# A change to a kernel

A Trainium2 kernel in raw Bass. Each change is traced through the code before it is run; then its result is given, and at the end why.

## The inputs

From the reference program:

~~~python
kernel_name = 'mk_sandwich_d1_jaxref_r4_f94bd4'
~~~

The reference program's inputs, by name, type and shape:

~~~text
L0_attn_hidden_states: float32 [4, 1024, 256]
L0_attn_Wq: float32 [256, 256]
L0_attn_Wk: float32 [256, 256]
L0_attn_Wv: float32 [256, 256]
L0_attn_Wb: float32 [4, 256]
L0_attn_conv_q: float32 [256, 4]
L0_attn_conv_k: float32 [256, 4]
L0_attn_conv_v: float32 [256, 4]
L0_attn_fir_s: float32 [4, 64, 3]
L0_attn_fir_m: float32 [4, 64, 15]
L0_attn_fir_l: float32 [4, 64, 63]
L0_attn_gate_w: float32 [4, 5, 256]
L0_attn_gate_b: float32 [4, 5]
L0_attn_log_temp: float32 [4, 1]
L0_attn_eps_param: float32 [4, 1]
L0_attn_norm_w: float32 [64]
L0_attn_Wo: float32 [256, 256]
L0_ffn_W_r: float32 [256, 256]
L0_ffn_W_k: float32 [256, 256]
L0_ffn_W_v: float32 [256, 256]
L0_ffn_mu_r: float32 [256]
L0_ffn_mu_k: float32 [256]
~~~

## The kernel

This version passes the check below. Parts that the changes do not touch are left out, as marked.

~~~python
from contextlib import ExitStack
import concourse.bass as bass
from concourse import mybir
F32 = mybir.dt.float32
ALU = mybir.AluOpType
ACT = mybir.ActivationFunctionType
AX = mybir.AxisListType.X
P = 128
B, L, D, H = 4, 1024, 256, 4
DK = D // H
C = 64
N = L // C
HALVES = D // P
PAIRS = H // 2
U = PAIRS * B
G4 = B
BLK = B * N
TAPS = 4
PAD = TAPS - 1
LP = L + PAD
NG = 6
MS0 = 48
ROWS = 2 * P - C
LEAD = 8
RING = LEAD + 1
GROUP = 4
GROUPS = N // GROUP
HALF = C // 2
KQ = ("k0", "k1", "q0", "q1")
# ... lines 30 to 36 left out
EPS, L2EPS = 1e-5, 1e-6
G_SHIFTED, G_STEPS = 5, 11
C_R, C_ID, C_UP, C_ONE = 0, 64, 192, 256
NONE = 4
NCONST = C_ONE + NONE
NSMALL = 3 * HALVES * TAPS + 2 * HALVES + 1 + PAIRS * 5 + 2 * PAIRS
def build(nc, x, out, wgate, consts, smalls, wq, wk, wv, wo, wr, wfk, wfv, fl, fms):
    ctx = ExitStack()
    with ctx:
# ... lines 46 to 49 left out
        xnT_dram = nc.dram_tensor("xnT_scratch", (P, HALVES, B, LP), F32, kind="Internal").ap()
        v_dram = nc.dram_tensor("v_scratch", (N, P, U, DK), F32, kind="Internal").ap()
        g_dram = nc.dram_tensor("gram_scratch", (N, P, U * C), F32, kind="Internal").ap()
        y_dram = nc.dram_tensor("solved_scratch", (GROUPS, P, HALF * HALF), F32, kind="Internal").ap()
        beta_dram = nc.dram_tensor("beta_scratch", (GROUPS, P, HALF), F32, kind="Internal").ap()
# ... lines 55 to 58 left out
        ones = cst[:, C_ONE:C_ONE + NONE]
        w = {k: sb("w_" + k, [P, HALVES, D]) for k in ("q", "k", "v", "o", "r", "fk", "fv")}
        w_gate = sb("w_gate", [P, HALVES, H * NG])
        small = sb("small", [P, NSMALL])
        conv_w = small[:, 0:24].rearrange("p (i h k) -> p i h k", i=3, h=HALVES)
# ... lines 64 to 68 left out
        neg_half = sb("neg_half", [P, U])
        powers = sb("powers", [P, 2, U])
# ... lines 71 to 90 left out
        M_TILES = L // P
        SA = 2 * M_TILES * D + HALVES * LP + HALVES * (C + L) + N * PAIRS * DK
# ... lines 93 to 96 left out
        xnT = carve(seq, sa, HALVES, LP)
        vT = carve(seq, sa, HALVES, C + L)
        vb = carve(seq, sa, N, PAIRS, DK)
        sc = [0]
        dx, xr, xk, rl, ka = (carve(seq, sc, HALVES, B * C) for _ in range(5))
        x1 = carve(seq, sc, 2, 2, D)
        G_blk, Y_blk, Y_tok, W_u = carve(seq, sc, HALF, HALF), carve(seq, sc, HALF, HALF), carve(seq, sc, 2 * U, C), carve(seq, sc, 2 * U, C)
        G_off, Q_off = carve(seq, sc, 2 * U, HALF), carve(seq, sc, U, HALF)
        prod = carve(seq, sc, HALF * HALF // 4)
        ssel = carve(seq, sc, RING, 2, U)
        beta_at = sc[0]
        beta_T = carve(seq, sc, PAIRS, P)
        beta_blk = carve(seq, sc, GROUPS, HALF)
        d2_blk = carve(seq, sc, 1, HALF)
        sf = [0]
        fprod = carve(seq, sf, 2 * FPAIRS, 2 * ROW)
        fsum = carve(seq, sf, 2 * FPAIRS, P)
        fgate = carve(seq, sf, PAIRS, 2 * ROW)
        assert sf[0] <= beta_at
        Y_tok4 = Y_tok.rearrange("p (s u) k -> p s u k", s=2)
        W_u4 = W_u.rearrange("p (s u) k -> p s u k", s=2)
        G_off4 = G_off.rearrange("p (s u) k -> p s u k", s=2)
        stats_a = sb("stats_a", [P, M_TILES, 6])
        mv_a = sb("mv_a", [P, M_TILES, 2])
        ve_a = sb("ve_a", [P, M_TILES])
        rs_a = sb("rs_a", [P, M_TILES])
        cva = sb("cva", [P, 2, 256])
        ac = [0]
# ... lines 125 to 131 stand in the diff
        qs, oms, ro = (take(1, U) for _ in range(3))
        xf = take(HALVES, B, C + 1)
        bn, mv, ve, rs = take(3, 2, 6), take(3, 2, 2), take(3, 2), take(3, 2)
        assert ac[0] <= A_V + A_T and sc[0] <= SA
        G_tok4 = G_tok.rearrange("p (s u) k -> p s u k", s=2)
        kq5 = kq.rearrange("p (s u) i t -> p s u i t", s=RING)
        atT4 = atT.rearrange("p (s u) t -> p s u t", s=RING)
        xwin4 = xwin.rearrange("p (s h) b t -> p s h b t", s=2)
        bank = [ctx.enter_context(nc.psum_tensor(f"bank{i}", [P, 512], F32)) for i in range(8)]
        s = {n: sem(n) for n in (
            "consts_in", "weights_in", "half_set", "pads_set",
            "xa_in", "a_stats", "a_rs", "a_normed", "a_xT", "a_xT_out", "a_xT_stored", "a_proj",
            "a_tap", "a_conv", "a_vT", "a_win", "a_win_out", "a_vb", "a_vb_stored", "a_gate",
            "a_gate_out",
# ... lines 146 to 153 stand in the diff
            "ymm", "st1", "r1", "t1", "x1", "st2", "r2", "xn2", "xT", "halo", "xf", "dx", "mix_r", "mix_k",
            "rmm", "kmm", "th", "rl", "ka", "vmm", "f2", "st3", "r3", "t3", "y_out", "stored")}
        block = ctx.enter_context(nc.Block())
        x4 = x.rearrange("b (n t) c -> b n t c", t=C)
        out4 = out.rearrange("b (n t) c -> b n t c", t=C)
        UPPER = [slice(0, 32), slice(64, 96)]
        HH = [slice(0, 64), slice(64, 128)]
        N_W = 7 + 1 + 1
        def grp(g):
            return slice(G4 * g, G4 * g + G4)
        def slot_of(n):
            return n % RING
        def group_first(n):
            g, last = divmod(n + LEAD, GROUP)
            return g if last == GROUP - 1 and g < GROUPS and n + LEAD >= 0 else None
        def solving(n):
            for third in range(3):
                g = group_first(n - 1 - third)
# ... lines 172 to 177 left out
        def _(sp):
# ... lines 179 to 181 left out
            for key, src in (("v", wv), ("q", wq), ("k", wk), ("o", wo), ("r", wr), ("fk", wfk), ("fv", wfv)):
                sp.dma_start(w[key][:, :, :], src.rearrange("(h p) d -> p h d", p=P)).then_inc(s["weights_in"], 16)
# ... lines 184 to 213 left out
            def window_in(m):
                if m >= N:
                    return
                if m >= 2:
                    for x in KQ:
                        sp.wait_ge(s["proj_" + x], m - 1)
                for hf in range(HALVES):
                    sp.dma_start(xwin4[:, m % 2, hf], xnT_dram[:, hf, :, C * m:C * m + C + PAD]).then_inc(
                        s["window_odd_in" if m % 2 else "window_even_in"], 16)
            def values_in(n):
                sp.wait_ge(s["vp"], n)
                sp.wait_ge(s["ov"], 2 * n)
                sp.dma_start(v_c, v_dram[n]).then_inc(s["v_in"], 16)
            def rows_in(n):
                sp.wait_ge(s["x1"], n)
                for bb in range(2):
                    for j in range(2):
                        sp.dma_start(x_in[HH[bb], j, :], x4[2 * j + bb, n]).then_inc(s["x_in"], 16)
            def rows_out(n):
                sp.wait_ge(s["y_out"], n + 1)
                for bb in range(2):
                    for j in range(2):
                        sp.dma_start(out4[2 * j + bb, n], y_out[HH[bb], j, :]).then_inc(s["stored"], 16)
            def gram_store(m):
                sp.wait_ge(s["g_tok_0"], m + 1)
# ... lines 239 to 251 stand in the diff
                sp.wait_ge(s["solved"], g)
                for i in range(GROUP):
                    m = GROUP * g + i
                    for half in range(2):
                        for hh in range(2):
                            at_ = 32 * i + 16 * half + 8 * hh
                            first = m * P * U * C + hh * C * U * C + half * (HALF * U * C + HALF)
                            src = bass.AP(g_dram.tensor, g_dram.offset + first, [[C, U], [U * C, HALF], [1, HALF]])
                            sp.dma_start(G_blk[at_:at_ + U], src).then_inc(s["g_blk_in"], 16)
            def solved_store(g):
                sp.wait_ge(s["solved"], g + 1)
                sp.dma_start(y_dram[g], Y_blk.rearrange("p i c -> p (i c)")).then_inc(s["y_stored"], 16)
            def solved_in(n):
                g, i = divmod(n, GROUP)
                landed = s["solved_odd_in" if n % 2 else "solved_even_in"]
                sp.wait_ge(s["y_stored"], 16 * (g + 1))
                if n >= 2:
                    sp.wait_ge(s["turned"], n - 1)
                    sp.wait_ge(s["off_a"], n - 1)
                for hh in range(2):
                    rows = slice(C * hh, C * hh + HALF)
                    src = bass.AP(g_dram.tensor, g_dram.offset + n * P * U * C + hh * C * U * C + HALF,
                                  [[U * C, HALF], [C, U], [1, HALF]])
                    sp.dma_start(G_off4[rows, n % 2], src).then_inc(landed, 16)
                    for half in range(2):
                        rows = slice(C * hh + HALF * half, C * hh + HALF * half + HALF)
                        first = g * P * HALF * HALF + (32 * i + 16 * half + 8 * hh) * HALF * HALF
                        src = bass.AP(y_dram.tensor, y_dram.offset + first, [[HALF, HALF], [HALF * HALF, U], [1, HALF]])
                        sp.dma_start(Y_tok4[rows, n % 2, :, HALF * half:HALF * half + HALF], src).then_inc(landed, 16)
            sp.wait_ge(s["beta_T"], PAIRS)
            for pr in range(PAIRS):
                for q in range(4):
                    hh, half = divmod(q, 2)
                    dst = bass.AP(beta_dram.tensor, beta_dram.offset + HALF * (16 * half + 8 * hh + G4 * pr),
                                  [[HALF, B], [HALF * P // GROUP, N], [1, HALF]])
                    sp.dma_start(dst, beta_T[0:BLK, pr, HALF * q:HALF * q + HALF]).then_inc(s["beta_out"], 16)
            sp.wait_ge(s["beta_out"], 16 * 4 * PAIRS)
            sp.dma_start(beta_blk, bass.AP(beta_dram.tensor, beta_dram.offset, [[HALF, P], [HALF * P, GROUPS], [1, HALF]])).then_inc(
                s["beta_in"], 16)
            sp.wait_ge(s["fir_mm"], TILES)
            sp.wait_ge(s["a_xT_stored"], 16 * B)
            sp.wait_ge(s["a_vb_stored"], 32 * B)
            window_in(0)
            window_in(1)
            sp.wait_ge(s["fir_out"], TILES // 4)
            values_in(0)
            rows_in(0)
            def chunk_step(n):
                m = n + LEAD
                if 0 <= n and n + 2 <= N:
                    values_in(n + 1)
# ... lines 303 to 309 stand in the diff
                    solved_in(n + 2)
                if group_first(n) is not None:
                    blocks_in(group_first(n))
                if 0 <= n - 1:
                    rows_out(n - 1)
                if 0 <= n and n + 1 < N:
                    rows_in(n + 1)
            for n in range(-LEAD, N + 1):
                chunk_step(n)
            sp.wait_ge(s["stored"], 64 * N)
        @block.gpsimd
        def _(pool):
            pool.memset(neg_half[:, :], -0.5).then_inc(s["half_set"], 1)
            pool.memset(powers[:, 0], 0.5).then_inc(s["half_set"], 1)
            pool.memset(powers[:, 1], -0.5).then_inc(s["half_set"], 1)
            pool.memset(xnT[:, :, 0:PAD], 0.0).then_inc(s["pads_set"], 1)
            pool.memset(vT[:, :, 0:C], 0.0).then_inc(s["pads_set"], 1)
            pool.memset(arena[:, A_V:A_V + A_T], 0.0).then_inc(s["toep_zero"], 1)
            half8 = neg_half[:, 0:U].rearrange("p (a u) -> p a u", a=1)
# ... lines 329 to 332 left out
            for b in range(B):
                sequence(b)
            for h in range(TILES // 2):
                pair = slice(2 * (h % FPAIRS), 2 * (h % FPAIRS) + 2)
                parts = fprod[:, pair, :].rearrange("p q (f w) -> p q f w", f=NF)
                pool.wait_ge(s["fir_prod"], 2 * h + 2)
                if h >= FPAIRS:
                    pool.wait_ge(s["fir_turn"], 2 * (h - FPAIRS) + 2)
                pool.tensor_tensor(fsum[:, pair, :], parts[:, :, 1], parts[:, :, 2], ALU.add).then_inc(s["fir_add"], 1)
                pool.wait_ge(s["fir_add"], h + 1)
                pool.tensor_tensor(fsum[:, pair, :], fsum[:, pair, :], parts[:, :, 0], ALU.add).then_inc(s["fir_sum"], 1)
            pool.wait_ge(s["fir_mm"], TILES)
            pool.wait_ge(s["fir_out"], TILES // 4)
            pool.wait_ge(s["g_step"], G_STEPS)
            pool.memset(S, 0.0).then_inc(s["S"], 1)
            pool.memset(xf, 0.0).then_inc(s["state_zero"], 1)
            pool.memset(Y_tok, 0.0).then_inc(s["state_zero"], 1)
            pool.wait_ge(s["state_zero"], 2)
# ... lines 351 to 358 stand in the diff
                pool.wait_ge(s["norms"], 2 * n + 1)
                pool.wait_ge(s["o1"], n)
                pool.tensor_tensor(qs.rearrange("p a (u o) -> p (a u) o", o=1), row_gate(3, n),
                                   rk[:, 1].rearrange("p (u o) -> p u o", o=1), ALU.mult).then_inc(s["norms"], 1)
            def values(n):
                pool.wait_ge(s["v_in"], 16 * n + 16)
                pool.wait_ge(s["norms"], 2 * n + 1)
                pool.wait_ge(s["rest"], n)
                pool.tensor_tensor(vp, v_c, rk[:, 0].rearrange("p (u o) -> p u o", o=1).broadcast_to((P, U, DK)),
                                   ALU.mult).then_inc(s["vp"], 1)
            def direct(n):
                pool.wait_ge(s["v_in"], 16 * n + 16)
                local = fir[:, :, :, :].rearrange("p d r (b n) -> p (r b) d n", n=N)[:, :, :, n:n + 1]
                pool.wait_ge(s["o2"], n)
                pool.tensor_tensor(ov, v_c, row_gate(4, n).broadcast_to((P, U, DK)), ALU.mult).then_inc(s["ov"], 1)
                pool.wait_ge(s["ov"], 2 * n + 1)
                ov4 = ov.rearrange("p u (d o) -> p u d o", o=1)
                pool.tensor_tensor(ov4, ov4, local, ALU.add).then_inc(s["ov"], 1)
# ... lines 377 to 386 left out
            def solve_column(g, j):
# ... lines 388 to 399 left out
                last = pool.tensor_tensor(into, into, part, ALU.add)
# ... lines 401 to 404 left out
            def power(n, src_sem, per, dst_sem, dst, src, k):
                pool.wait_ge(s[src_sem], n * per + per)
                pool.tensor_tensor(dst, src, half8 if k == U else neg_half[:, 0:k], ALU.pow).then_inc(s[dst_sem], 1)
# ... lines 408 to 412 left out
            def output(n):
                pool.wait_ge(s["t3"], n + 1)
                pool.wait_ge(s["stored"], 64 * n)
                pool.tensor_tensor(y_out, t3, x1[:, n % 2], ALU.add).then_inc(s["y_out"], 1)
# ... lines 417 to 427 left out
            def chunk_step(n):
# ... lines 429 to 432 left out
                if now:
                    power(n, "oms", 2, "ro", ro, oms, U)
                if ahead:
                    direct(n + 1)
                    norms(n + 1)
# ... lines 438 to 451 left out
        def _(act):
# ... lines 453 to 455 left out
            def a_xT_out(b, q):
# ... lines 457 to 461 left out
                act.activation(xnT[:, :, PAD + 256 * q:PAD + 256 * q + 256],
                               bank[q % 2][:, :].rearrange("p (h t) -> p h t", h=HALVES), ACT.Copy).then_inc(s["a_xT_out"], 1)
            def a_tap(b, i):
                act.wait_ge(s["a_proj"], b * 8 + i + 1)
                act.wait_ge(s["a_vT"], b * 8 + (i - 1 if i >= 2 else 0))
                act.activation(cva[:, i % 2, :], bank[2 + i % 2][:, PAD:PAD + 256], ACT.Copy,
                               scale=conv_w[:, 2, i % 2, PAD:PAD + 1]).then_inc(s["a_tap"], 1)
# ... lines 469 to 473 left out
            def a_win_out(b, i):
                act.wait_ge(s["a_win"], b * 8 + i + 1)
                act.activation(vwin[:, P * (i % 2):P * (i % 2) + P, bass.ds(b * N + 4 * (i // 2), 4)],
                               bank[4 + i % 2][:, :].rearrange("p (k c) -> p c k", k=4), ACT.Copy).then_inc(s["a_win_out"], 1)
            def a_vb(b, i):
# ... lines 479 to 481 left out
                for hh in range(2):
                    act.activation(vb[HH[hh], 4 * q:4 * q + 4, pr, :], units(bank[4 + pr][64:128, :], P)[:, :, HH[hh]],
# ... lines 484 to 516 left out
                act.activation(fgate[:, pr, :], bank[6 + pr][:, 0:2 * ROW], ACT.Copy).then_inc(s["fgate"], 1)
            act.wait_ge(s["beta_mm"], 1)
            for pr in range(PAIRS):
                act.activation(beta_T[0:BLK, pr, :], bank[6 + pr][0:BLK, 2 * ROW:2 * ROW + P], ACT.Copy).then_inc(s["beta_T"], 1)
            for m in range(TILES // 4):
                act.wait_ge(s["fir_turn"], 4 * m + 4)
                act.activation(fir[:, 8 * (m % 8):8 * (m % 8) + 8, m // 8, :],
                               bank[4 + m % 2][:, :].rearrange("p (d w) -> p d w", w=BLK), ACT.Copy).then_inc(s["fir_out"], 1)
            act.wait_ge(s["fir_mm"], TILES)
            def tap(m, t):
                act.wait_ge(s["proj_" + KQ[t]], m + 1)
                act.wait_ge(s["silu_" + KQ[t]], m)
                act.activation(cv[:, t], bank[t % 2][:, 0:B * (C + PAD)].rearrange("p (b t) -> p b t", b=B)[:, :, PAD:],
                               ACT.Copy, scale=conv_w[:, 1 - t // 2, t % 2, PAD:PAD + 1]).then_inc(s["tap_" + KQ[t]], 1)
            def silu(m, t):
                kind, g = t // 2, t % 2
                act.wait_ge(s["conv_" + KQ[t]], 3 * m + 3)
                if m >= RING:
# ... lines 535 to 544 stand in the diff
                if m >= 2:
                    act.wait_ge(s["g_odd_stored" if m % 2 else "g_even_stored"], 16 * (m // 2))
                act.activation(G_tok4[:, m % 2, grp(g), :], units(bank[2][:, :], P)[:, :, 0:C], ACT.Copy).then_inc(s[f"g_tok_{g}"], 1)
            def ktok_out(n):
                act.wait_ge(s["ktr"], n + 1)
                act.wait_ge(s["state"], n)
                act.activation(k_tok, units(bank[0][:, :]), ACT.Copy).then_inc(s["ktok"], 1)
            def off_out(n):
                act.wait_ge(s["off_a"], n + 1)
                act.wait_ge(s["off_b"], n)
                act.activation(Q_off, bank[3][:, 0:U * HALF].rearrange("p (u k) -> p u k", k=HALF), ACT.Copy).then_inc(s["q_off"], 1)
            def u_out(n):
                act.wait_ge(s["umm"], n * 1 + 1)
                act.activation(ut, units(bank[4][:, :]), ACT.Copy).then_inc(s["ut"], 1)
            def state_out(n):
                act.wait_ge(s["state"], n * 1 + 1)
                act.wait_ge(s["omm"], n * 1 + 1)
                act.activation(S, units(bank[7][:, :]), ACT.Copy).then_inc(s["S"], 1)
            def o_square(n):
                act.wait_ge(s["o2"], n * 1 + 1)
                act.activation(osq, o2, ACT.Square).then_inc(s["osq"], 1)
# ... lines 566 to 568 left out
            def xf_out(n):
                act.wait_ge(s["xT"], n * 1 + 1)
                act.wait_ge(s["halo"], n * 1 + 1)
                for hf in range(HALVES):
# ... lines 573 to 578 left out
            def k_square(n):
                act.wait_ge(s["rl"], n * 1 + 1)
                act.wait_ge(s["vmm"], n * 1)
                act.activation(ka, rl, ACT.Square).then_inc(s["ka"], 1)
# ... lines 583 to 586 left out
            def chunk_step(n):
                m = n + LEAD
                lead, now, before, ahead = m < N, 0 <= n < N, 0 <= n - 1, 0 <= n + 1 < N
                if lead:
                    tap(m, 0)
                    tap(m, 1)
                if now:
                    u_out(n)
                if before:
                    xf_out(n - 1)
                if ahead:
                    off_out(n + 1)
                if lead:
                    silu(m, 0)
                    silu(m, 1)
                if now:
                    state_out(n)
                if lead:
                    tap(m, 2)
                    tap(m, 3)
                if before:
                    k_relu(n - 1)
# ... lines 609 to 614 stand in the diff
                    silu(m, 2)
                    silu(m, 3)
                    square(m, 2)
                    square(m, 3)
                if ahead:
                    ktok_out(n + 1)
                if now:
                    oT_out(n)
                if lead:
                    gram_out(m, 0)
                    gram_out(m, 1)
            for n in range(-LEAD, N + 1):
                chunk_step(n)
        @block.vector
        def _(dve):
            dve.wait_ge(s["weights_in"], 16 * N_W)
            dve.wait_ge(s["consts_in"], 16)
            def a_row_stats(b):
# ... lines 633 to 642 left out
                nc.vector.tensor_scalar(ve_a[:, :].rearrange("p (m o) -> p m o", o=1), mv_a[:, :, 1:2], EPS, None,
                                        ALU.add).then_inc(s["a_stats"], 1)
# ... lines 645 to 650 left out
            def a_conv(b, q):
                for j in range(PAD):
                    for i in range(2):
# ... lines 654 to 657 left out
                        nc.vector.scalar_tensor_tensor(cva[:, i, :], bank[2 + i][:, j:j + 256],
                                                       conv_w[:, 2, i, j:j + 1], cva[:, i, :],
                                                       ALU.mult, ALU.add).then_inc(s["a_conv"], 1)
            def a_gates(b):
                dve.wait_ge(s["a_gate"], b * 1 + 1)
                dst = gates.rearrange("p g r (b m two) -> p b g r m two", b=B, two=2)
                for par in range(2):
                    src = bank[6][HH[par], 0:M_TILES * H * NG].rearrange("p (m h g) -> p h g m", h=H, g=NG)
                    for hh in range(2):
                        for pr in range(PAIRS):
                            nc.vector.tensor_copy(dst[HH[hh], b, :, pr, :, par], src[:, 2 * pr + hh]).then_inc(s["a_gate_out"], 1)
# ... lines 669 to 686 left out
            def gates_shifted():
# ... lines 688 to 690 left out
                then(nc.vector.tensor_scalar(mix_scale[:, :], mix_eps[:, :], -5.0, 1.0, ALU.mult, ALU.add))
                for g in range(5):
                    for pr in range(PAIRS):
                        last = nc.vector.tensor_scalar(gates[:, g, pr, :], gates[:, g, pr, :], gb[:, pr, g:g + 1],
                                                       inv_temp[:, pr:pr + 1], ALU.add, ALU.mult)
# ... lines 696 to 706 left out
            then(nc.vector.tensor_reduce(gmax[:, :, :], mixing.rearrange("p g r w -> p r w g"), AX, ALU.add))
# ... lines 708 to 712 left out
            for pr in range(PAIRS):
                last = nc.vector.tensor_scalar(mixing[:, :, pr, :], mixing[:, :, pr, :], mix_eps[:, pr:pr + 1], None, ALU.add)
            then(last)
            then(nc.vector.tensor_scalar(gates[:, 5], gates[:, 5], 0.5, 0.5, ALU.mult, ALU.add))
# ... lines 717 to 724 left out
                if q >= 2 * FPAIRS:
                    dve.wait_ge(s["fir_sum"], (q - 2 * FPAIRS) // 2 + 1)
                nc.vector.tensor_tensor(fprod[:, q % (2 * FPAIRS), :], bank[q % 4][:, 0:2 * ROW], fgate[:, q // (TILES // 2), :],
                                        ALU.mult).then_inc(s["fir_prod"], 1)
            dve.wait_ge(s["fir_mm"], TILES)
            dve.wait_ge(s["state_zero"], 2)
            def over(ap, u=G4):
                return ap.rearrange("p (o k) -> p o k", o=1).broadcast_to((ap.shape[0], u, C))
            def per_row(ap, g=None):
                v = ap.rearrange("p a (u o) -> p (a u) o", o=1)
                return v.broadcast_to((P, U, C)) if g is None else v[:, grp(g)].broadcast_to((P, G4, C))
            def conv(n, t):
                ps = bank[t % 2][:, 0:B * (C + PAD)].rearrange("p (b t) -> p b t", b=B)
                for j in range(PAD):
                    if j == 0:
                        dve.wait_ge(s["tap_" + KQ[t]], n + 1)
                    else:
                        dve.wait_ge(s["conv_" + KQ[t]], 3 * n + j)
# ... lines 743 to 757 stand in the diff
                    dve.wait_ge(s["omm"], m - RING + 1)
                nc.vector.tensor_tensor(atT4[:, slot_of(m), grp(g)], units(bank[2][:, :], P)[:, :, C:P], over(up),
                                        ALU.mult).then_inc(s[f"at_{g}"], 1)
            def blocks_scaled(g):
                dve.wait_ge(s["beta_in"], 16)
                dve.wait_ge(s["g_blk_in"], 16 * 4 * GROUP * (g + 1))
                flat = G_blk.rearrange("p i j -> p (i j)")
                nc.vector.tensor_scalar(d2_blk[:, 0], flat[:, 0:HALF * HALF:HALF + 1], L2EPS, None, ALU.add).then_inc(s["d2"], 1)
                dve.wait_ge(s["d2"], 3 * g + 1)
                nc.vector.reciprocal(d2_blk[:, 0], d2_blk[:, 0]).then_inc(s["d2"], 1)
                dve.wait_ge(s["d2"], 3 * g + 2)
                nc.vector.tensor_tensor(d2_blk[:, 0], d2_blk[:, 0], beta_blk[:, g], ALU.mult).then_inc(s["d2"], 1)
                dve.wait_ge(s["d2"], 3 * g + 3)
                by_row = d2_blk.rearrange("p a (i o) -> p (a i) o", o=1).broadcast_to((P, HALF, HALF))
                nc.vector.scalar_tensor_tensor(G_blk, G_blk, -1.0, by_row, ALU.mult, ALU.mult).then_inc(s["g_scaled"], 1)
            def solved_turn(n):
                dve.wait_ge(s["solved_odd_in" if n % 2 else "solved_even_in"], 96 * (n // 2 + 1))
                dve.wait_ge(s["umm"], max(n - 1, 0))
                nc.vector.transpose(W_u4[:, n % 2], Y_tok4[:, n % 2]).then_inc(s["turned"], 1)
            def off_in(n):
# ... lines 778 to 780 left out
                nc.vector.tensor_tensor(corner, corner, bank[3][:, U * HALF:2 * U * HALF].rearrange("p (u k) -> p u k", k=HALF),
                                        ALU.subtract).then_inc(s["w_u"], 1)
            def rest_in(n):
                dve.wait_ge(s["ks_mm"], n * 1 + 1)
                dve.wait_ge(s["vp"], n * 1 + 1)
                dve.wait_ge(s["umm"], n * 1)
                nc.vector.tensor_tensor(rest, vp, units(bank[4][:, :]), ALU.subtract).then_inc(s["rest"], 1)
            def o_scaled(n):
                dve.wait_ge(s["omm"], n * 1 + 1)
                dve.wait_ge(s["norms"], n * 2 + 2)
                dve.wait_ge(s["o2"], n * 1)
                nc.vector.tensor_tensor(o1, units(bank[5][:, :]), per_row(qs), ALU.mult).then_inc(s["o1"], 1)
            def o_summed(n):
                dve.wait_ge(s["o1"], n * 1 + 1)
                dve.wait_ge(s["ov"], n * 2 + 2)
                dve.wait_ge(s["on"], n * 1)
                nc.vector.tensor_tensor(o2, o1, ov, ALU.add).then_inc(s["o2"], 1)
            def o_meansq(n):
                dve.wait_ge(s["osq"], n * 1 + 1)
                nc.vector.tensor_reduce(oms[:, 0], osq, AX, ALU.add).then_inc(s["oms"], 1)
                dve.wait_ge(s["oms"], n * 2 + 1)
                nc.vector.tensor_scalar(oms[:, 0], oms[:, 0], 1.0 / DK, EPS, ALU.mult, ALU.add).then_inc(s["oms"], 1)
# ... lines 803 to 806 left out
            def row_stats(n, i, name, src, eps, normed):
                dve.wait_ge(s[normed], n * 1)
                dve.wait_ge(s[name], n * 3)
                for j in range(2):
                    last = nc.vector.bn_stats(bn[:, i, j, :], src[:, j, :])
# ... lines 812 to 817 left out
                nc.vector.tensor_scalar(ve[:, i].rearrange("p (j o) -> p j o", o=1), mv[:, i, :, 1:2], eps, None,
                                        ALU.add).then_inc(s[name], 1)
            def row_norm(n, i, dst, src, name):
                for j in range(2):
                    last = nc.vector.tensor_scalar(dst[:, j, :], src[:, j, :], mv[:, i, j, 0:1], rs[:, i, j:j + 1],
# ... lines 823 to 827 left out
            def residual(n):
# ... lines 829 to 832 left out
                dve.wait_ge(s["x_in"], n * 64 + 64)
                dve.wait_ge(s["y_out"], max(n - 1, 0))
                nc.vector.tensor_tensor(x1[:, n % 2], t1, x_in, ALU.add).then_inc(s["x1"], 1)
# ... lines 836 to 841 left out
            def shifted(n):
# ... lines 843 to 845 left out
                for hf in range(HALVES):
                    nc.vector.tensor_tensor(dx[:, hf].rearrange("p (b t) -> p b t", b=B), xf[:, hf, :, 1:],
                                            xf[:, hf, :, 0:C], ALU.subtract).then_inc(s["dx"], 1)
            def mix(n, i, dst):
# ... lines 850 to 852 left out
                for hf in range(HALVES):
                    nc.vector.scalar_tensor_tensor(dst[:, hf].rearrange("p (b t) -> p b t", b=B),
                                                   dx[:, hf].rearrange("p (b t) -> p b t", b=B), mu[:, i, hf:hf + 1],
                                                   xf[:, hf, :, 0:C], ALU.mult, ALU.add).then_inc(s[("mix_r", "mix_k")[i]], 1)
            def ffn_out(n):
# ... lines 858 to 860 left out
                nc.vector.scalar_tensor_tensor(f2, th, 1.0, bank[6][:, :].rearrange("p (j c) -> p j c", j=2),
                                               ALU.add, ALU.mult).then_inc(s["f2"], 1)
# ... lines 863 to 869 left out
            def chunk_step(n):
                m = n + LEAD
                lead, now, before, ahead = m < N, 0 <= n < N, 0 <= n - 1, 0 <= n + 1 < N
                if now:
                    rest_in(n)
                if lead:
                    conv(m, 0)
                    conv(m, 1)
                if solving(n)[1] == 0:
                    blocks_scaled(solving(n)[0])
                if ahead:
                    solved_turn(n + 1)
                if before:
                    shifted(n - 1)
                    mix(n - 1, 1, xk)
                if now:
                    o_scaled(n)
                    o_summed(n)
                if before:
                    mix(n - 1, 0, xr)
                if lead:
                    conv(m, 2)
                    conv(m, 3)
                if now:
# ... lines 894 to 900 stand in the diff
                    at_parts(m, 0)
                    sumsq_out(m)
                if before:
                    ffn_out(n - 1)
                    f_stats(n - 1)
                if lead:
                    at_parts(m, 1)
                if now:
                    y_stats(n)
                if before:
                    f_normed(n - 1)
                if now:
                    residual(n)
                    x_stats(n)
                    x_normed(n)
            for n in range(-LEAD, N + 1):
                chunk_step(n)
        @block.tensor
        def _(pe):
            mm = nc.tensor.matmul
            pe.wait_ge(s["consts_in"], 16)
            pe.wait_ge(s["weights_in"], 16 * N_W)
            def a_xT(b, q):
                pe.wait_ge(s["a_normed"], b * 8 + 2 * q + 2)
                pe.wait_ge(s["a_xT_out"], b * 4 + (q - 1 if q >= 1 else 0))
                for hf in range(HALVES):
# ... lines 927 to 930 left out
            def a_proj(b, q):
                pe.wait_ge(s["a_xT_out"], b * 4 + q + 1)
                for oh in range(2):
                    i = 2 * q + oh
                    pe.wait_ge(s["a_conv"], b * 24 + (6 * (q - 1) + 5 + oh if i >= 2 else 0))
                    for kh in range(HALVES):
                        last = mm(bank[2 + oh][:, 0:PAD + 256], w["v"][:, kh, P * oh:P * oh + P],
                                  xnT[:, kh, 256 * q:256 * q + 256 + PAD], start=(kh == 0), stop=(kh == 1))
# ... lines 939 to 948 left out
            def a_gate(b):
                pe.wait_ge(s["a_gate_out"], b * 8)
                for m in range(M_TILES):
                    for kh in range(HALVES):
                        last = mm(bank[6][:, H * NG * m:H * NG * (m + 1)], xnT[:, kh, PAD + P * m:PAD + P * m + P],
# ... lines 954 to 979 left out
            def fir_tile(q):
# ... lines 981 to 986 left out
                for hh in range(2):
                    for i in range(2):
                        d = 2 * dp + i
                        cin = (GC // 2) * hh + d % (GC // 2)
                        last = mm(out_[HH[i], :, 64 * hh:64 * hh + C], vwin[:, P * pr + 64 * hh + d, :],
# ... lines 992 to 999 left out
            def fir_gates(pr):
                pe.wait_ge(s["g_step"], G_STEPS)
                for f in range(NF):
                    for i in range(2):
                        last = mm(bank[6 + pr][HH[i], P * f:P * f + P], gates[:, 2 - f, pr, :], ident, start=True, stop=True)
                last.then_inc(s["fgate_mm"], 1)
            def beta_turn():
                for pr in range(PAIRS):
                    pe.wait_ge(s["fgate"], pr + 1)
                    last = mm(bank[6 + pr][0:BLK, 2 * ROW:2 * ROW + P], gates[:, 5, pr, :], ident, start=True, stop=True)
# ... lines 1010 to 1013 left out
                    fir_gates(0)
                    fir_gates(1)
                if q == 8:
                    beta_turn()
                if q < TILES:
                    fir_tile(q)
                if q >= LAG and q % 2:
                    fir_turn(q - LAG)
                    fir_turn(q - LAG + 1)
            pe.wait_ge(s["fir_prod"], TILES)
            pe.wait_ge(s["fir_out"], TILES // 4)
            pe.wait_ge(s["state_zero"], 1)
            pe.wait_ge(s["beta_T"], PAIRS)
            for z in (7, 3):
                for hf in range(HALVES):
                    mm(bank[z][:, 256 * hf:256 * hf + 256], ident, xf[:, 0, 0:B, 0:C], start=True, stop=True)
            def proj(m, kind, g):
                if kind == 0:
# ... lines 1032 to 1038 stand in the diff
                    pe.wait_ge(s["conv_" + KQ[g]], 3 * m + 3)
                for kh in range(HALVES):
# ... lines 1041 to 1054 stand in the diff
                pe.wait_ge(s["conv_q0"], 3 * min(n - 1 + LEAD, N - 1) + 3)
                pe.wait_ge(s["ktok"], n)
                for u in range(U):
                    for q in HH:
                        last = mm(bank[0][q, C * u:C * u + C], kq5[q, slot_of(n), u, 0, :], rstack[q], start=True, stop=True)
                last.then_inc(s["ktr"], 1)
            def gram(m, g):
                pe.wait_ge(s["silu_" + KQ[g]], m + 1)
                pe.wait_ge(s["silu_" + KQ[2 + g]], m + 1)
                pe.wait_ge(s[f"g_tok_{1 - g}"], m + g)
                for u in range(G4):
                    for q in HH:
                        last = mm(bank[2][q, P * u:P * u + P], kq5[q, slot_of(m), G4 * g + u, 0, :],
                                  kq5[q, slot_of(m), G4 * g + u], start=True, stop=True)
                last.then_inc(s[f"gram_{g}"], 1)
            def off_first(n):
                pe.wait_ge(s["solved_odd_in" if n % 2 else "solved_even_in"], 96 * (n // 2 + 1))
                pe.wait_ge(s["w_u"], n)
                for u in range(U):
                    for hh in range(2):
                        top, low = slice(C * hh, C * hh + HALF), slice(C * hh + HALF, C * hh + C)
                        last = mm(bank[3][low, HALF * u:HALF * u + HALF], G_off4[top, n % 2, u], Y_tok4[top, n % 2, u, 0:HALF],
                                  start=True, stop=True)
                last.then_inc(s["off_a"], 1)
            def off_second(n):
                pe.wait_ge(s["q_off"], n + 1)
                pe.wait_ge(s["turned"], n + 1)
                for u in range(U):
                    for hh in range(2):
                        top, low = slice(C * hh, C * hh + HALF), slice(C * hh + HALF, C * hh + C)
                        last = mm(bank[3][top, HALF * (U + u):HALF * (U + u) + HALF], Q_off[low, u], W_u4[low, n % 2, u, HALF:C],
                                  start=True, stop=True)
                last.then_inc(s["off_b"], 1)
            def scan_k(n):
                pe.wait_ge(s["S"], n + 1)
                pe.wait_ge(s["oT"], n)
                for u in range(U):
                    for q in HH:
                        last = mm(bank[4][q, C * u:C * u + C], kq5[q, slot_of(n), u, 0, :], S[q, u, :], start=True, stop=True)
                last.then_inc(s["ks_mm"], 1)
            def scan_u(n):
                pe.wait_ge(s["w_u"], n + 1)
                pe.wait_ge(s["rest"], n + 1)
                for u in range(U):
                    for q in HH:
                        last = mm(bank[4][q, C * u:C * u + C], W_u4[q, n % 2, u, :], rest[q, u, :], start=True, stop=True)
                last.then_inc(s["umm"], 1)
            def scan_state(n):
                pe.wait_ge(s["ut"], n + 1)
                pe.wait_ge(s["ktok"], n + 1)
                for u in range(U):
                    for q in HH:
                        last = mm(bank[7][q, C * u:C * u + C], k_tok[q, u, :], ut[q, u, :], start=False, stop=False,
                                  skip_group_check=True)
                last.then_inc(s["state"], 1)
            def scan_o(n):
                pe.wait_ge(s["at_0"], n + 1)
                pe.wait_ge(s["at_1"], n + 1)
                pe.wait_ge(s["ut"], n + 1)
                pe.wait_ge(s["t1"], n)
                for u in range(U):
                    for q in HH:
                        mm(bank[5][q, C * u:C * u + C], kq5[q, slot_of(n), u, 1, :], S[q, u, :], start=True, stop=False)
                    for q in HH:
                        last = mm(bank[5][q, C * u:C * u + C], atT4[q, slot_of(n), u, :], ut[q, u, :], start=False, stop=True)
                last.then_inc(s["omm"], 1)
            def o_turn(n):
                pe.wait_ge(s["on"], n + 1)
                pe.wait_ge(s["xf"], 2 * n)
                for u in range(U):
                    for q in HH:
                        last = mm(bank[4][q, C * u:C * u + C], o_n[q, u, :], rstack[q], start=True, stop=True)
                last.then_inc(s["oT_mm"], 1)
            def tokens(lhs, wt, dst, k_first=0):
                for j in range(2):
                    for kh in range(HALVES):
                        last = mm(dst[:, 256 * j:256 * j + 256], lhs[:, kh, P * j:P * j + P], wt[:, kh, :],
# ... lines 1132 to 1137 left out
            def x_turn(n):
# ... lines 1139 to 1141 left out
                for hf in range(HALVES):
# ... lines 1143 to 1146 left out
            def ffn_k(n):
# ... lines 1148 to 1150 left out
                for oh in range(2):
                    for kh in range(HALVES):
                        last = mm(bank[5][:, 256 * oh:256 * oh + 256], w["fk"][:, kh, P * oh:P * oh + P], xk[:, kh, :],
# ... lines 1154 to 1163 left out
            def chunk_step(n):
                m = n + LEAD
                lead, now, before, ahead = m < N, 0 <= n < N, 0 <= n - 1, 0 <= n + 1 < N
                if now:
                    scan_k(n)
                if lead:
                    proj(m, 0, 0)
                    proj(m, 0, 1)
# ... lines 1172 to 1175 left out
                if before:
                    x_turn(n - 1)
                if now:
                    scan_o(n)
                    scan_state(n)
                if lead:
                    proj(m, 1, 0)
                    proj(m, 1, 1)
                if ahead:
                    off_second(n + 1)
                if before:
                    ffn_k(n - 1)
                    ffn_r(n - 1)
                if ahead:
                    k_turn(n + 1)
                if lead:
                    gram(m, 0)
# ... lines 1193 to 1199 stand in the diff
                    gram(m, 1)
                if now:
                    y_rows(n)
            for n in range(-LEAD, N + 1):
                chunk_step(n)
def constants():
    import numpy as np
    c = np.zeros((P, NCONST), np.float32)
    i = np.arange(P) % C
    j = np.arange(C)
    c[:, C_ID:C_ID + P] = np.eye(P)
    c[:, C_R:C_R + C] = i[:, None] == j[None, :]
    c[:, C_UP:C_UP + C] = i[:, None] <= j[None, :]
    c[:, C_ONE:] = 1.0
    return c
def kernel(**inputs):
    import numpy as np
# ... lines 1217 to 1228 left out
    arrays = {
# ... lines 1230 to 1234 left out
        "smalls": np.concatenate([
            *(g[k].reshape(HALVES, P, TAPS).transpose(1, 0, 2).reshape(P, -1) for k in ("attn_conv_q", "attn_conv_k", "attn_conv_v")),
            *(g[k].reshape(HALVES, P).T for k in ("ffn_mu_r", "ffn_mu_k")),
# ... lines 1238 to 1244 left out
    a = {k: nc.dram_tensor(k, v.shape, F32, kind="ExternalInput").ap() for k, v in arrays.items()}
    out = nc.dram_tensor("out", (B, L, D), F32, kind="ExternalOutput").ap()
# ... lines 1247 to 1250 left out
~~~

## The check

Each version is built for the chip and then run in the instruction-level simulator with its race detector on. The run must end, and the outputs must be finite and agree with the reference within bounds. A version can fail by a data race, a semaphore race, a deadlock, NaN or inf, wrong values, a read of memory that it has not written, or a refusal by the build. The simulator fills memory that was never written with NaN and refuses most reads of bytes that still belong to an earlier tile.

## Change 1, to the kernel above

~~~diff
--- before.py
+++ after.py
@@ -125,7 +125,7 @@
         def take(*shape):
             return carve(arena, ac, *shape)
         kq, atT = take(RING * U, 2, C), take(RING * U, C)
-        xwin, cv, sq, G_tok = take(2 * HALVES, B, C + PAD), take(4, B, C), take(U, C), take(2 * U, C)
+        xwin, cv, sq, G_tok = take(2 * HALVES, B, C + PAD), take(4, B, C), take(2 * U, C), take(2 * U, C)
         v_c, vp, S, rest, ut, ov, o1, o2, osq, o_n, oT, k_tok = (take(U, DK) for _ in range(12))
         x_in, t1, xn2, th, f2, t3, y_out = (take(2, D) for _ in range(7))
         rk = take(2, U)
@@ -146,8 +146,8 @@
             "g_step", "g_exp",
             "toep_zero", "toep_even_in", "toep_odd_in", "fir_mm", "fir_prod", "fir_add", "fir_sum", "fir_turn", "fir_out", "fgate_mm", "fgate",
             "beta_mm", "beta_T", "beta_out", "beta_in",
-            "state_zero", "window_even_in", "window_odd_in", "v_in", "x_in", *(f"{k}_{x}" for k in ("proj", "tap", "conv", "silu") for x in KQ), "square_q0", "square_q1",
-            "sumsq", "diag_in", "ssel_k", "ssel_q", "norms", "vp", "ov", "ktr", "ktok", "gram_0", "gram_1", "at_0", "at_1",
+            "state_zero", "window_even_in", "window_odd_in", "v_in", "x_in", *(f"{k}_{x}" for k in ("proj", "tap", "conv", "silu", "square") for x in KQ),
+            "sumsq_k", "sumsq_q", "ssel", "norms", "vp", "ov", "ktr", "ktok", "gram_0", "gram_1", "at_0", "at_1",
             "g_tok_0", "g_tok_1", "g_even_stored", "g_odd_stored", "g_blk_in", "d2", "g_scaled", "y_zero", "solve", "solved", "y_stored",
             "solved_even_in", "solved_odd_in", "turned", "off_a", "q_off", "off_b", "w_u", "ks_mm", "rest",
             "umm", "ut", "state", "omm", "S", "o1", "o2", "osq", "oms", "ro", "on", "oT_mm", "oT",
@@ -239,13 +239,6 @@
                 sp.wait_ge(s["g_tok_1"], m + 1)
                 sp.dma_start(g_dram[m], G_tok4[:, m % 2].rearrange("p u k -> p (u k)")).then_inc(
                     s["g_odd_stored" if m % 2 else "g_even_stored"], 16)
-            def diagonal_in(m):
-                sp.wait_ge(s["g_odd_stored" if m % 2 else "g_even_stored"], 16 * (m // 2 + 1))
-                if m >= RING:
-                    sp.wait_ge(s["norms"], 2 * (m - RING) + 1)
-                for hh in range(2):
-                    src = bass.AP(g_dram.tensor, g_dram.offset + m * P * U * C + hh * C * U * C, [[U * C + 1, C], [C, U], [1, 1]])
-                    sp.dma_start(ssel[HH[hh], slot_of(m), 0].rearrange("p (u o) -> p u o", o=1), src, allow_slow_non_contiguous=True).then_inc(s["diag_in"], 16)
             def blocks_in(g):
                 sp.wait_ge(s["g_even_stored"], 16 * (2 * g + 2))
                 sp.wait_ge(s["g_odd_stored"], 16 * (2 * g + 2))
@@ -303,7 +296,6 @@
                 if m < N:
                     window_in(m + 2)
                     gram_store(m)
-                    diagonal_in(m)
                 if solving(n)[1] == 2:
                     solved_store(solving(n)[0])
                 if 0 <= n + 2 < N and n + 2 >= 0:
@@ -351,8 +343,7 @@
             def row_gate(g, n):
                 return gates[:, g, :, :].rearrange("p r (b n) -> p (r b) n", n=N)[:, :, bass.ds(n, 1)]
             def norms(n):
-                pool.wait_ge(s["ssel_k"], n + 1)
-                pool.wait_ge(s["ssel_q"], n + 1)
+                pool.wait_ge(s["ssel"], n + 1)
                 pool.wait_ge(s["norms"], 2 * n)
                 pool.wait_ge(s["vp"], n)
                 pool.tensor_tensor(rk, ssel[:, slot_of(n)], powers[:, :, :], ALU.pow).then_inc(s["norms"], 1)
@@ -535,10 +526,11 @@
                     act.wait_ge(s["omm"], m - RING + 1)
                 act.activation(kq5[:, slot_of(m), grp(g), kind, :], cv[:, t], ACT.Silu).then_inc(s["silu_" + KQ[t]], 1)
             def square(m, t):
-                g = t - 2
+                kind, g = t // 2, t % 2
                 act.wait_ge(s["silu_" + KQ[t]], m + 1)
-                act.wait_ge(s["sumsq"], m)
-                act.activation(sq[:, grp(g), :], kq5[:, slot_of(m), grp(g), 1, :], ACT.Square).then_inc(s["square_" + KQ[t]], 1)
+                act.wait_ge(s["sumsq_" + "kq"[kind]], m)
+                act.activation(sq[:, U * kind + G4 * g:U * kind + G4 * g + G4, :], kq5[:, slot_of(m), grp(g), kind, :],
+                               ACT.Square).then_inc(s["square_" + KQ[t]], 1)
             def gram_out(m, g):
                 act.wait_ge(s[f"gram_{g}"], m + 1)
                 act.wait_ge(s[f"at_{g}"], m + 1)
@@ -609,6 +601,9 @@
                     k_square(n - 1)
                 if now:
                     o_square(n)
+                if lead:
+                    square(m, 0)
+                    square(m, 1)
                 if before:
                     r_tanh(n - 1)
                 if lead:
@@ -743,15 +738,13 @@
                     nc.vector.scalar_tensor_tensor(cv[:, t], ps[:, :, j:j + C], conv_w[:, 1 - t // 2, t % 2, j:j + 1],
                                                    cv[:, t], ALU.mult, ALU.add).then_inc(s["conv_" + KQ[t]], 1)
             def sumsq_out(m):
-                dve.wait_ge(s["sumsq"], m + 1)
+                dve.wait_ge(s["sumsq_k"], m + 1)
+                dve.wait_ge(s["sumsq_q"], m + 1)
                 if m >= RING:
                     dve.wait_ge(s["norms"], 2 * (m - RING) + 1)
-                sums = bank[1][:, 0:U * NONE].rearrange("p (u w) -> p u w", w=NONE)[:, :, 0:1]
-                nc.vector.tensor_scalar(ssel[:, slot_of(m), 1].rearrange("p (u o) -> p u o", o=1), sums, L2EPS, None,
-                                        ALU.add).then_inc(s["ssel_q"], 1)
-            def diagonal_eps(m):
-                dve.wait_ge(s["diag_in"], 32 * (m + 1))
-                nc.vector.tensor_scalar(ssel[:, slot_of(m), 0], ssel[:, slot_of(m), 0], L2EPS, None, ALU.add).then_inc(s["ssel_k"], 1)
+                sums = bank[1][:, 0:2 * U * NONE].rearrange("p (u w) -> p u w", w=NONE)[:, :, 0:1]
+                nc.vector.tensor_scalar(ssel[:, slot_of(m)].rearrange("p a (u o) -> p (a u) o", o=1), sums, L2EPS, None,
+                                        ALU.add).then_inc(s["ssel"], 1)
             def at_parts(m, g):
                 dve.wait_ge(s[f"gram_{g}"], m + 1)
                 if m >= RING:
@@ -894,7 +887,6 @@
                     o_meansq(n)
                 if ahead:
                     off_in(n + 1)
-                    diagonal_eps(n + 1)
                 if now:
                     o_normed(n)
                 if lead:
@@ -1032,7 +1024,7 @@
                     pe.wait_ge(s["window_odd_in" if m % 2 else "window_even_in"], 32 * (m // 2 + 1))
                     if m >= 1:
                         pe.wait_ge(s["conv_" + KQ[2 + g]], 3 * m)
-                        pe.wait_ge(s["ssel_q"], m)
+                        pe.wait_ge(s["ssel"], m)
                     if g == 0:
                         pe.wait_ge(s["ktok"], max(m - LEAD + 1, 0))
                 else:
@@ -1041,14 +1033,15 @@
                     last = mm(bank[g][:, 0:B * (C + PAD)], w["kq"[kind]][:, kh, P * g:P * g + P],
                               xwin4[:, m % 2, kh], start=(kh == 0), stop=(kh == 1))
                 last.then_inc(s["proj_" + KQ[2 * kind + g]], 1)
-            def sumsq(m):
-                for x in KQ[2:]:
+            def sumsq(m, kind):
+                for x in KQ[2 * kind:2 * kind + 2]:
                     pe.wait_ge(s["square_" + x], m + 1)
                 pe.wait_ge(s["conv_q1"], 3 * m + 3)
                 for u in range(U):
                     for q in HH:
-                        last = mm(bank[1][q, NONE * u:NONE * u + NONE], sq[q, u], ones[q], start=True, stop=True)
-                last.then_inc(s["sumsq"], 1)
+                        last = mm(bank[1][q, NONE * (U * kind + u):NONE * (U * kind + u) + NONE], sq[q, U * kind + u], ones[q],
+                                  start=True, stop=True)
+                last.then_inc(s["sumsq_" + "kq"[kind]], 1)
             def k_turn(n):
                 pe.wait_ge(s["silu_k0"], n + 1)
                 pe.wait_ge(s["silu_k1"], n + 1)
@@ -1193,7 +1186,8 @@
                 if now:
                     o_turn(n)
                 if lead:
-                    sumsq(m)
+                    sumsq(m, 0)
+                    sumsq(m, 1)
                 if before:
                     ffn_v(n - 1)
                 if lead:
~~~

### Trace

1. Hunks in order.
 - `sq` goes from `take(U, C)` to `take(2 * U, C)`; everything later in `arena` moves by 512 floats.
 - Semaphore list: `square_k0`, `square_k1`, `sumsq_k`, `sumsq_q`, `ssel` come in; `sumsq`, `diag_in`, `ssel_k`, `ssel_q` go out.
 - SP: `diagonal_in` and its call go.
 - Pool: `norms` waits once on `ssel`.
 - ACT: `square` takes `kind`, writes `sq[U * kind + G4 * g ...]`; `square(m, 0)` and `square(m, 1)` are added after `o_square`.
 - DVE: `sumsq_out` reads 64 columns of bank 1 and writes both halves of an `ssel` slot; `diagonal_eps` goes.
 - PE: `proj` waits on `ssel`; `sumsq(m, kind)` runs twice and writes bank 1.

2. Does the larger `sq` still fit? `assert ac[0] <= A_V + A_T and sc[0] <= SA` guards it. In floats: `kq` 9*8*2*64 = 9216, `atT` 4608, `xwin` 4*4*67 = 1072, `cv` 1024, `sq` now 1024, `G_tok` 1024, twelve of 512 = 6144, seven of 512 = 3584, `rk` 16, three of 8 = 24, `xf` 2*4*65 = 520, the statistics 36 + 12 + 6 + 6 = 60. The sum is 28316, against 27804 before. `A_V` and `A_T` stand in lines left out, so the limit cannot be formed. `vwin` alone appears to span 256*64 = 16384 floats. Nothing printed shows an overflow; growth is 2 KiB.

3. Does every name resolve? `f"{k}_{x}" for k in ("proj", "tap", "conv", "silu", "square")` gives `square_k0` to `square_q1`. `"sumsq_" + "kq"[kind]` gives `sumsq_k` and `sumsq_q`. `ssel` the semaphore is a dictionary key, separate from the buffer. No printed line still uses `ssel_k`, `ssel_q`, `diag_in` or `sumsq`. The count grows by one.

4. Are the shapes legal? In `square`, the source `kq5[:, slot, grp(g), kind, :]` is (128, 4, 64) and so is the target; for kind 1, g 1 the rows are 12 to 16 of 16, in range. In `sumsq`, `sq[q, U * kind + u]` is 64 partitions by 64 columns, `ones[q]` is 64 by 4, and the output is 64 partitions by 4 columns. The last start is 4*15 = 60, ending at 64 of 512. In `sumsq_out`, `bank[1][:, 0:64]` as (16, 4) then `[:, :, 0:1]` is (128, 16, 1). The target (128, 2, 8), regrouped `p a (u o) -> p (a u) o`, is (128, 16, 1) with contiguous rows. VectorE reads one PSUM input and writes SBUF, which is permitted.

5. Is the value for k the one the diagonal gave? `gram` forms, for unit u and half q, k.T @ k over DK, so entry (t, t) is the sum of squares of token t. The new matmul sums `sq` over the 64 rows of half q onto partition t of the same half. Index U*0 + u lands in `ssel[:, slot, 0, u]`, which `powers[:, 0]` meets in `norms`; q lands in half 1 as before. `L2EPS` is added once to both. The results agree to rounding.

6. First trip on ACT, m = 0 (n = -8). Order: taps 0, 1, silu 0, 1, taps 2, 3, then `square(0, 0)` and `square(0, 1)`. They wait `silu_k0 >= 1` and `silu_k1 >= 1`, incremented by the earlier ACT instructions, and `sumsq_k >= 0`. Then silu 2, 3 and squares 2, 3. PE `sumsq(0, 0)` waits both k squares and `conv_q1 >= 3`; `sumsq(0, 1)` waits both q squares. DVE `sumsq_out(0)` waits `sumsq_k >= 1`, `sumsq_q >= 1`, then raises `ssel` to 1. PE's `proj(1, 0, g)` waits `ssel >= 1`. No cycle here.

7. Middle trip, m = 9, n = 1. Could the added ACT squares stall something PE needs in order to reach `sumsq(8, 0)`? `square(9, 0)` waits `sumsq_k >= 9`, raised by `sumsq(8, 0)` in the previous PE trip. That one needs only squares of m = 8, earlier on ACT, and `conv_q1 >= 27`. PE must also have passed `ktr`, `gram(8, 0)` and `o_turn(0)`. ACT's later `oT_out` and `gram_out` of the previous trip stand ahead of `square(9, 0)`, and already need PE past `o_turn` and `gram(8, 1)`, both around or after `sumsq(8)` in PE order. So the new wait is met by then.

8. `sq` reuse: `square(9, 0)` overwrites rows 0 to 4 after `sumsq_k >= 9`, so the PE reads of m = 8 are complete. The kinds use disjoint rows: 0 to 8 and 8 to 16. A wait on `sumsq_k` alone suffices for kind 0.

9. `kq5` reuse: does `silu(m + 9, 0)` overwrite the slot while `square(m, 0)` reads? The square must finish for `sumsq_k`, then `ssel`, then `proj(m + 1)`, then the tap and conv that the later silu waits for through `conv_k0`. The chain is closed by semaphores. The q read has the same chain.

10. Bank 1 collisions. The Trainium skill's PSUM page says two engines on one bank and quadrant at once raise an error. Writers and readers for one m, from the q1 projection on: `proj(m, 1, 1)`, `tap` then `conv` for q1, `sumsq` behind `conv_q1 >= 3m + 3`, `sumsq_out` behind both counts, `proj(m + 1, 0, 1)` behind `ssel >= m + 1`. ACT's tap is ordered before the conv by `tap_q1`. Two consecutive `sumsq` calls are both PE from the same row groups in the same order, and the reader waits for the second. Does `start=True` spoil neighbours? That page says it clears bits, not data, and no group accumulates afterwards, so the k sums stay.

11. `ssel` reuse at m = 9: slot 0 is rewritten after `norms >= 1`, which `norms(0)` raises on its pow that reads slot 0. The DVE reaches that wait in trip n = 1; Pool runs `norms(0)` as `norms(n + 1)` of trip n = -1. Fine. `norms(0)` waits `ssel >= 1`, met in trip -8. Only one instruction now increments `ssel`, so no count mixes two sources. The earlier `fprod` overlay on `seq` is finished: DVE waits `fir_mm` TILES before the chunk loop.

12. What went with `diagonal_in`? Its wait on the gram stores ordered only the diagonal read. `blocks_in(g)` still waits both at 16*(2g + 2): for g = 0, m = 0, 2 and 1, 3, and no later store is yet issued by SP there. `gram_out(m)` waits 16*(m // 2), so stores of one parity stay one at a time: m = 2 waits 16, m = 14 waits 112. `solved_in` reads `g_dram[n]` after SP has passed `blocks_in` of that group. Removing `diagonal_eps` drops only `ssel_k`, whose sole reader was `norms`.

13. Last trip: m = 15 at n = 7. `sumsq_out(15)` waits `norms >= 13`, from `norms(6)` in Pool's trip n = 5, and raises `ssel` to 16. `norms(7)`, in Pool's trip n = 6, needs `ssel >= 8`, met long before. No `proj(16)` exists.

14. Weighing. The riskiest new access is the wider use of bank 1, closed by `pe.wait_ge(s["ssel"], m)` and the `conv_q1` wait. The remaining doubt is the arena bound, whose terms are unprinted. The forecast is that the version passes.

Verdict before the run: it passes the check (chance of passing: 89 in 100).

### Result

The version passed the check.

## Why change 1 passed

A near version failed with a data race:

~~~text
PsumBankConflict: PSUM bank conflict (core 0): PE WRITE(bank1) and the earlier DVE READ(bank1) both use PSUM bank 1, partitions 0-31, and nothing orders them: the earlier instruction is DVE instruction #328 and engine PE is only synchronized with DVE instructions through #326.
Prior Instruction I-4121 : DVE TensorScalarPtr wait:S[sumsq_k]>=1 out=[dt.float32@seq_set+8704:[[10374, 128], [1, 8]]] in=[dt.float32@bank1_set:[[512, 128], [4, 8]], 0.000001] op0=AluOpType.add reverse0=False op1=AluOpType.bypass reverse1=False apply_transpose=False is_tensor_scalar_addr=False is_scalar_tensor_tensor=False is_tensor_tensor_scan=False negate_second_output=False  update:S[ssel_k]++1
[cut]
~~~

From that version to this one (the hunks that bear on the fault; 3 others are left out):

~~~diff
--- before.py
+++ after.py
@@ -739,11 +738,12 @@
                     nc.vector.scalar_tensor_tensor(cv[:, t], ps[:, :, j:j + C], conv_w[:, 1 - t // 2, t % 2, j:j + 1],
                                                    cv[:, t], ALU.mult, ALU.add).then_inc(s["conv_" + KQ[t]], 1)
-            def sumsq_out(m, kind):
-                dve.wait_ge(s["sumsq_" + "kq"[kind]], m + 1)
+            def sumsq_out(m):
+                dve.wait_ge(s["sumsq_k"], m + 1)
+                dve.wait_ge(s["sumsq_q"], m + 1)
                 if m >= RING:
                     dve.wait_ge(s["norms"], 2 * (m - RING) + 1)
-                sums = bank[1][:, U * NONE * kind:U * NONE * kind + U * NONE].rearrange("p (u w) -> p u w", w=NONE)[:, :, 0:1]
-                nc.vector.tensor_scalar(ssel[:, slot_of(m), kind].rearrange("p (u o) -> p u o", o=1), sums, L2EPS, None,
-                                        ALU.add).then_inc(s["ssel_" + "kq"[kind]], 1)
+                sums = bank[1][:, 0:2 * U * NONE].rearrange("p (u w) -> p u w", w=NONE)[:, :, 0:1]
+                nc.vector.tensor_scalar(ssel[:, slot_of(m)].rearrange("p a (u o) -> p (a u) o", o=1), sums, L2EPS, None,
+                                        ALU.add).then_inc(s["ssel"], 1)
             def at_parts(m, g):
                 dve.wait_ge(s[f"gram_{g}"], m + 1)
@@ -892,6 +892,5 @@
                 if lead:
                     at_parts(m, 0)
-                    sumsq_out(m, 0)
-                    sumsq_out(m, 1)
+                    sumsq_out(m)
                 if before:
                     ffn_out(n - 1)
~~~

The place most easily broken is bank 1. `sumsq(m, 0)` and `sumsq(m, 1)` both write it, at columns 0 to 31 and 32 to 63, and DVE then reads it. PE's second call waits only for the q squares and `conv_q1`, so nothing holds it back for a DVE read that starts after the first call.

This version's `sumsq_out(m)` waits for `sumsq_k` and `sumsq_q` before its single read, so both groups of writes are complete. The next writer, `proj(m + 1, 0, 1)`, waits for `ssel`, which that read increments.

The near version read once per kind, behind `dve.wait_ge(s["sumsq_" + "kq"[kind]], m + 1)`. The message shows that read, I-4121, waiting only for `sumsq_k>=1`, and an unordered PE write to bank 1, partitions 0-31. The PE instruction is cut from the message; it is likely a matmul of `sumsq(0, 1)`.

The deciding rule is on the skill's PSUM page and in the message: two engines on one bank and quadrant need an order, even at disjoint columns. The simulator pass settles nothing about the chip; there the version was not run.

The trace in hindsight. The forecast was right. Step 10 decided it: it puts `sumsq_out` "behind both counts" and notes that the reader waits for the second `sumsq` call, which is what the near version lacked.

Step 1 is false in "reads 64 columns of bank 1": `[:, :, 0:1]` takes one column in four, so 16 of the 64.

Step 11 rests the end of the `fprod` overlay on `fir_mm` alone, whose increments are in left-out lines; the printed `dve.wait_ge(s["state_zero"], 2)`, raised after Pool's wait for `fir_out`, is the stronger closing line.

Step 2 left the arena limit open because `A_V` and `A_T` are not printed; the pass settles that the assert holds.

To carry over. When one PSUM bank receives two groups of matmuls and another engine reads the first group's columns, check that the read waits for the last write of both groups, or that the later writes wait for the read; disjoint columns do not separate them.
